# A change to a kernel

A Trainium2 kernel in raw Bass. Each change is traced through the code before it is run; then its result is given, and at the end why.

## The inputs

From the reference program:

~~~python
kernel_name = 'mk_xattn_ffn_d2_seqx_r2_98ad44'
~~~

The reference program's inputs, by name, type and shape:

~~~text
x: float32 [4, 1024, 512]
ctx_1024: float32 [4, 64, 512]
mask_BxS2_bf1: bool [4, 64]
L0_ffn_rhs: float32 [512, 512]
L1_xattn_Wq: float32 [512, 1024]
L1_xattn_Wk: float32 [512, 1024]
L1_xattn_Wv: float32 [512, 1024]
L1_xattn_Wo: float32 [1024, 512]
L1_xattn_inv_temp: float32 [16]
L1_ffn_router_w: float32 [2, 8, 512]
L1_ffn_router_b: float32 [2, 8]
L1_ffn_expert_w: float32 [2, 8, 512, 512]
L1_ffn_expert_b: float32 [2, 8, 512]
~~~

## The kernel

This version passes the check below. Parts that the changes do not touch are left out, as marked.

~~~python
import concourse.bass as bass
from concourse import mybir
from contextlib import ExitStack
P = 128
BATCH, SEQ, D = 4, 1024, 512
KV = 64
HEADS, DH = 16, 64
TOPK = 32
EXPERTS, LAYERS, CHOICES = 8, 2, 2
TOKENS = BATCH * SEQ
TILES = TOKENS // P
TPB = SEQ // P
DC = D // P
PAIRS = HEADS // 2
G = 2
GROUPS = TILES // G
GPB = GROUPS // BATCH
SLOTS = (CHOICES * TOKENS + EXPERTS * (P - 1)) // P
TOKEN_ZERO = TOKENS // 2
LN_EPS = 1e-5
NORM_EPS = 1e-8
# ... lines 22 to 24 left out
TAKEN = -3.4e38
# ... lines 26 to 35 left out
def wait_for(eng, sem, count):
    eng.wait_ge(sem, count)
    if not isinstance(count, int):
        eng.sem_inc(HELD["waited"], 1)
def free_slot(eng, released, t, depth, per=1):
    if not isinstance(t, int) or t >= depth:
        wait_for(eng, released, (t - depth + 1) * per)
def pipeline(eng, count, stages, slots=2):
    stages = [(stage[0], stage[1], stage[2] if len(stage) > 2 else count) for stage in stages]
    cuts = sorted({cut for lag, _, steps in stages for cut in (lag, min(lag + slots, lag + steps), lag + steps)})
    for a, b in zip(cuts, cuts[1:]):
        live = [(lag, stage) for lag, stage, steps in stages if lag <= a < lag + steps]
        def window(w, place):
            for lag, stage in live:
                stage(w - lag, (place - lag) % slots)
        looped = (b - a) // slots * slots if all(a - lag >= slots for lag, _ in live) else 0
        if looped >= 2 * slots:
            with eng.Fori(0, looped // slots) as body:
                for n in range(slots):
                    window(body * slots + (a + n), a + n)
            a += looped
        for w in range(a, b):
            window(w, w)
def build(nc, x, ctxT, ctx, mask, rhs, WqT, Wk, Wv, Wo, inv_temp, rwT, rb, ewT, eb, out):
    top = ExitStack()
    with top:
        def scope(recycle=False):
# ... lines 63 to 69 left out
            def sb(name, shape, dt=fp32):
                return stack.enter_context(nc.sbuf_tensor(name, shape, dt))
            def ps(name, shape, dt=fp32):
                return stack.enter_context(nc.psum_tensor(name, shape, dt))
            def sem(name):
                if not recycle:
                    return stack.enter_context(nc.semaphore(name))
                used.append(nc.alloc_semaphore(name))
                return used[-1]
            return stack, sb, ps, sem
        keep, sb, ps, sem = scope()
        top.enter_context(keep)
        X = sb("X", [P, TILES, D])
# ... lines 83 to 85 left out
        maskrow = sb("maskrow", [1, BATCH, HEADS // 2, KV], bf16)
# ... lines 87 to 89 left out
        made = nc.dram_tensor("made", (SLOTS * P, D), fp32, kind="Internal").ap()
        constants(nc, scope, ident, identb, mhalf, onesrow, maskrow, mask)
        attention, asb, _, _ = scope()
        with attention:
            KT = asb("KT", [P, PAIRS, BATCH * KV])
            VT = asb("VT", [P, PAIRS, BATCH * KV])
            wq = asb("wq", [P, DC, D], bf16)
            wscale = asb("wscale", [P, D])
            phase_a(nc, scope, X, x, ctxT, ctx, ident, mhalf, KT, VT, Wk, Wv, inv_temp, rhs, wq, wscale)
            phase_b(nc, scope, X, wq, wscale, identb, mhalf)
            phase_c(nc, scope, X, KT, VT, WqT, Wo, ident, mhalf, maskrow, onesrow)
        routing, rsb, _, _ = scope()
        with routing:
            R = Routing(rsb)
            W = rsb("expert_W", [P, EXPERTS, DC, D])
            for layer in range(LAYERS):
                route(nc, scope, R, layer, X, W, ident, mhalf, rwT, rb, ewT, hidden, made)
                experts(nc, scope, R, layer, W, ident, eb, hidden, made)
            combine(nc, scope, R, X, made, out)
def constants(nc, scope, ident, identb, mhalf, onesrow, maskrow, mask):
    stack, sb, ps, sem = scope()
    with stack:
        m8 = sb("m8", [1, BATCH, KV], u8)
# ... lines 113 to 117 left out
        def _(sp):
            sp.dma_start(m8[0:1, :, :], mask.rearrange("(o b) s -> o b s", o=1)).then_inc(mask_in, 16)
            sp.wait_ge(mask_in, 16)
# ... lines 121 to 131 left out
        def _(dve):
            dve.wait_ge(mask_in, 16)
            for n in range(HEADS // 2):
                dve.tensor_scalar(maskrow[0:1, :, n, :], m8[0:1, :, :], 1.0, -MASKED, ALU.subtract, ALU.mult)
def rstd_steps(pool, rstd, nmr, mv, mhalf, chain, base, done):
    pool.tensor_scalar(rstd, mv[:, :, 1], LN_EPS, None, ALU.add).then_inc(chain, 1)
    pool.tensor_scalar(nmr, mv[:, :, 0], -1.0, None, ALU.mult).then_inc(chain, 1)
# ... lines 139 to 141 left out
    pool.tensor_tensor(nmr, nmr, rstd, ALU.mult).then_inc(done, 1)
def phase_a(nc, scope, X, x, ctxT, ctx, ident, mhalf, KT, VT, Wk, Wv, inv_temp, rhs, wq, wscale):
    stack, sb, ps, sem = scope()
    with stack:
        DEEP = 4
        cT = sb("a_cT", [P, DC, BATCH * KV])
        cn = sb("a_cn", [KV, BATCH, D])
# ... lines 149 to 155 left out
        probs = sb("a_probs", [P, DEEP, G, KV])
        Z = sb("a_Z", [P, DEEP, G])
        rZ = sb("a_rZ", [P, DEEP, G])
        pT = sb("a_pT", [KV, DEEP, G, P])
        wk = sb("a_wk", [P, DC, HEADS * DH])
        wv = sb("a_wv", [P, DC, HEADS * DH])
        it = sb("a_it", [P, PAIRS])
# ... lines 163 to 173 left out
        c_in = sem("a_c_in")
        x_in = [sem(f"a_x_in{n}") for n in range(DEEP)]
# ... lines 176 to 193 left out
        it_in = sem("a_it_in")
        it_done = sem("a_it_done")
        k_mm = sem("a_k_mm")
        v_mm = sem("a_v_mm")
        k_out = sem("a_k_out")
        v_out = sem("a_v_out")
        w_chain = sem("a_w_chain")
        wabs_done = sem("a_wabs_done")
        wmax_done = sem("a_wmax_done")
        block = stack.enter_context(nc.Block())
        xv = x.rearrange("(t p) d -> p t d", p=P)
        S = psS[:, 0:G * KV].rearrange("p (g s) -> p g s", g=G)
# ... lines 206 to 214 stand in the diff
            pipeline(sp, GROUPS, [(0, load)], DEEP)
        AT = 3
        WT = 9
        @block.vector
        def _(dve):
            def stats(i, s):
                wait_for(dve, x_in[s], (i // DEEP + 1) * 16)
                free_slot(dve, rstd_done, i, DEEP)
                for g in range(G):
                    last = dve.bn_stats(bn[:, s, g, :], X[:, i * G + g, :])
                last.then_inc(bn_done, 1)
                wait_for(dve, bn_done, i + 1)
                for g in range(G):
                    last = dve.bn_aggr(mv[:, s, g, :], bn[:, s, g, :])
                last.then_inc(mv_done, 1)
            def row_max(i, s):
                wait_for(dve, s_mm, i + 1)
                free_slot(dve, p_done, i, DEEP)
                dve.tensor_reduce(nmax[:, s, :], S, AX.X, ALU.max, negate=True).then_inc(nmax_done, 1)
            def inverse(i, s):
                wait_for(dve, p_done, i + 1)
                free_slot(dve, x_done, i, DEEP)
                dve.reciprocal(rZ[:, s, :], Z[:, s, :]).then_inc(rZ_done, 1)
            def residual(i, s):
                wait_for(dve, o_mm, i + 1)
                wait_for(dve, rZ_done, i + 1)
                for g in range(G):
                    xt = X[:, i * G + g, :]
                    last = dve.scalar_tensor_tensor(xt, psO[:, g, :], rZ[:, s, g:g + 1], xt, ALU.mult, ALU.add)
                last.then_inc(x_done, 1)
            def copy_V(p, s):
                wait_for(dve, v_mm, p + 1)
                dve.tensor_copy(VT[:, bass.ds(p, 1), :].rearrange("p o n -> p (o n)"),
                                psV[:, 0:BATCH * KV]).then_inc(v_out, 1)
            def quantize_rhs(n, s):
                if n == 0:
                    dve.wait_ge(w_in, 16)
                    dve.tensor_reduce(wabs[:, :], w[:, :, :].rearrange("p k n -> p n k"), AX.X, ALU.max,
                                      apply_absolute_value=True).then_inc(wabs_done, 1)
                if n == 1:
                    dve.wait_ge(wmax_done, 1)
                    dve.tensor_scalar(wscale[:, :], wmax[:, :], 1e-12, 1.0 / INT8_MAX, ALU.max,
                                      ALU.mult).then_inc(w_chain, 1)
                    dve.wait_ge(w_chain, 1)
                    dve.reciprocal(winv[:, :], wscale[:, :]).then_inc(w_chain, 1)
                if n == 2:
                    dve.wait_ge(w_chain, 2)
                    for k in range(DC):
                        dve.tensor_tensor(w[:, k, :], w[:, k, :], winv[:, :], ALU.mult).then_inc(w_chain, 1)
# ... lines 264 to 273 left out
            dve.tensor_scalar(it8[:, :], it[:, :], DH ** -0.5, None, ALU.mult).then_inc(it_done, 1)
            pipeline(dve, GROUPS, [(4, row_max), (0, stats), (5, inverse), (6, residual), (AT, copy_V, PAIRS),
                                   (WT, quantize_rhs, 6)], DEEP)
        @block.gpsimd
        def _(pool):
            def rstds(i, s):
# ... lines 280 to 286 left out
            pipeline(pool, GROUPS, [(0, rstds), (WT, reduce_rhs, 1)], DEEP)
        @block.scalar
        def _(act):
            def norm(i, s):
                wait_for(act, rstd_done, i + 1)
                free_slot(act, yT_mm, i, 2)
                for g in range(G):
                    last = act.activation(y[:, s % 2, g, :], X[:, i * G + g, :], ACT.Identity,
                                          bias=nmr[:, s, g:g + 1], scale=rstd[:, s, g:g + 1])
                last.then_inc(y_done, 1)
            def copy_yT(i, s):
                wait_for(act, yT_mm, i + 1)
                free_slot(act, s_mm, i, 2)
                act.activation(yT[:, s % 2, :, :, :], psT[:, :, :, :], ACT.Copy).then_inc(yT_done, 1)
            def exps(i, s):
                wait_for(act, nmax_done, i + 1)
                free_slot(act, pT_mm, i, DEEP)
                free_slot(act, rZ_done, i, DEEP)
                for g in range(G):
                    last = act.activation(probs[:, s, g, :], S[:, g, :], ACT.Exp, bias=nmax[:, s, g:g + 1],
                                          accum_out=Z[:, s, g:g + 1])
                last.then_inc(p_done, 1)
            def copy_pT(i, s):
                wait_for(act, pT_mm, i + 1)
                free_slot(act, o_mm, i, DEEP)
                act.activation(pT[:, s, :, :], PT, ACT.Copy).then_inc(pT_done, 1)
            def copy_K(p, s):
                wait_for(act, k_mm, p + 1)
# ... lines 315 to 320 stand in the diff
            act.wait_ge(it_done, 1)
            pipeline(act, GROUPS, [(1, norm), (2, copy_yT), (4, exps), (5, copy_pT), (AT, copy_K, PAIRS)], DEEP)
        @block.tensor
        def _(pe):
            pe.wait_ge(c_in, 32)
            def transpose_y(i, s):
                wait_for(pe, y_done, i + 1)
                free_slot(pe, yT_done, i, 1)
                for g in range(G):
                    for k in range(DC):
                        mm = pe.transpose(psT[:, g, k, :], y[:, s % 2, g, k * P:(k + 1) * P], ident[:, :])
                mm.then_inc(yT_mm, 1)
            def scores(i, s):
                wait_for(pe, yT_done, i + 1)
                free_slot(pe, p_done, i, 1)
                for g in range(G):
                    for k in range(DC):
                        mm = pe.matmul(S[:, g, :], yT[:, s % 2, g, k, :],
                                       cT[:, k, bass.ds((i // GPB) * KV, KV)], start=(k == 0), stop=(k == DC - 1))
# ... lines 340 to 352 left out
            def keys_values(p, s):
                for weights, acc, loaded, done, released in ((wk, psK, wk_in, k_mm, k_out), (wv, psV, wv_in, v_mm, v_out)):
                    if isinstance(p, int) and p == 0:
                        pe.wait_ge(loaded, 16)
                    free_slot(pe, released, p, 1)
                    for k in range(DC):
                        mm = pe.matmul(acc[:, 0:BATCH * KV], weights[:, k, p * P:(p + 1) * P], cT[:, k, :],
                                       start=(k == 0), stop=(k == DC - 1))
                    mm.then_inc(done, 1)
            pipeline(pe, GROUPS, [(2, transpose_y), (5, transpose_p), (6, values), (3, scores), (AT, keys_values, PAIRS)],
                     DEEP)
def phase_b(nc, scope, X, wq, wscale, identb, mhalf):
    stack, sb, ps, sem = scope()
    with stack:
# ... lines 367 to 398 left out
        def _(dve):
            dve.memset(minus_round[:, :], -ROUND).then_inc(constant, 1)
            def stats(i, s):
                free_slot(dve, rstd_done, i, DEEP)
                for g in range(G):
                    last = dve.bn_stats(bn[:, s, g, :], X[:, i * G + g, :])
                last.then_inc(bn_done, 1)
                wait_for(dve, bn_done, i + 1)
                for g in range(G):
                    last = dve.bn_aggr(mv[:, s, g, :], bn[:, s, g, :])
                last.then_inc(mv_done, 1)
            def quantize(i, s):
                wait_for(dve, y_done, i + 1)
                dve.tensor_reduce(amax[:, s, :], y[:, s, :, :], AX.X, ALU.max,
                                  apply_absolute_value=True).then_inc(sc_chain, 1)
                wait_for(dve, sc_chain, i * 4 + 1)
                dve.tensor_scalar(scale[:, i % (2 * DEEP), :], amax[:, s, :], 1e-12, 1.0 / INT8_MAX, ALU.max,
                                  ALU.mult).then_inc(sc_chain, 1)
# ... lines 417 to 419 left out
                for g in range(G):
                    yt = y[:, s, g, :]
                    last = dve.tensor_scalar(yt, yt, inv[:, s, g:g + 1], INT8_MAX, ALU.mult, ALU.min)
                last.then_inc(sc_chain, 1)
# ... lines 424 to 426 left out
            def rescale(i, s):
                wait_for(dve, o_mm, i + 1)
                free_slot(dve, x_done, i, 2)
                for g in range(G):
                    last = dve.scalar_tensor_tensor(delta[:, s % 2, g, :], psO[:, s % 2, g, :],
                                                    scale[:, i % (2 * DEEP), g:g + 1], wscale[:, :], ALU.mult, ALU.mult)
                last.then_inc(d_done, 1)
            pipeline(dve, GROUPS, [(0, stats), (5, rescale), (2, quantize)], DEEP)
        @block.gpsimd
        def _(pool):
            def rstds(i, s):
# ... lines 438 to 441 left out
            def residual(i, s):
                wait_for(pool, d_done, i + 1)
                xt = X[:, bass.ds(i * G, G), :]
                pool.tensor_tensor(xt, delta[:, s % 2, :, :], xt, ALU.add).then_inc(x_done, 1)
            pipeline(pool, GROUPS, [(6, residual), (0, rstds)], DEEP)
        @block.scalar
        def _(act):
            def norm(i, s):
                wait_for(act, rstd_done, i + 1)
                free_slot(act, q_done, i, DEEP)
                for g in range(G):
                    last = act.activation(y[:, s, g, :], X[:, i * G + g, :], ACT.Identity,
                                          bias=nmr[:, s, g:g + 1], scale=rstd[:, s, g:g + 1])
                last.then_inc(y_done, 1)
# ... lines 456 to 460 left out
            def copy_qT(i, s):
                wait_for(act, qT_mm, i + 1)
                free_slot(act, o_mm, i, 2)
                act.activation(qT[:, s % 2, :, :, :], psT[:, s % 2, :, :, :], ACT.Copy).then_inc(qT_done, 1)
            act.wait_ge(constant, 1)
            pipeline(act, GROUPS, [(1, norm), (4, copy_qT), (3, unround)], DEEP)
        @block.tensor
        def _(pe):
# ... lines 469 to 483 left out
            pipeline(pe, GROUPS, [(4, transpose_q), (4, product)], DEEP)
def phase_c(nc, scope, X, KT, VT, WqT, Wo, ident, mhalf, maskrow, onesrow):
    stack, sb, ps, sem = scope()
    with stack:
        HK = KV // 2
        M = sb("c_M", [P, 2, DC, HEADS * KV])
# ... lines 490 to 493 left out
        wo = sb("c_wo", [P, 2, D])
        bn = sb("c_bn", [P, 2, 1, 6])
        mv = sb("c_mv", [P, 2, 1, 2])
        rstd = sb("c_rstd", [P, 2, 1])
        nmr = sb("c_nmr", [P, 2, 1])
        y = sb("c_y", [P, D])
        yT = sb("c_yT", [P, 2, DC, P])
        S = sb("c_S", [P, 2, HEADS, KV])
        nmax = sb("c_nmax", [P, HEADS])
        SN = sb("c_SN", [P, HEADS, HK])
        W = sb("c_W", [P, 2, HEADS, HK])
        top = sb("c_top", [P, 2, HEADS, HK // 2 + 1])
# ... lines 506 to 512 stand in the diff
        aT = sb("c_aT", [P, PAIRS, P])
        psY = ps("c_psY", [P, DC, P])
        psS = ps("c_psS", [P, HEADS, KV])
        psA = ps("c_psA", [P, PAIRS, P])
        psO = ps("c_psO", [P, D])
        psM = ps("c_psM", [P, DC, P])
        psU = ps("c_psU", [P, D])
        wq_in = [sem(f"c_wq_in{n}") for n in range(2)]
        wo_in = [sem(f"c_wo_in{n}") for n in range(2)]
        blocks_zero = sem("c_blocks_zero")
        kb_done = sem("c_kb_done")
        vb_done = sem("c_vb_done")
        m_mm = sem("c_m_mm")
        m_done = sem("c_m_done")
        u_mm = sem("c_u_mm")
        u_done = sem("c_u_done")
        bn_done = sem("c_bn_done")
        mv_done = sem("c_mv_done")
        chain = sem("c_chain")
        rstd_done = sem("c_rstd_done")
        y_done = sem("c_y_done")
        yT_mm = sem("c_yT_mm")
        yT_done = sem("c_yT_done")
        s_mm = sem("c_s_mm")
        s_done = sem("c_s_done")
# ... lines 538 to 543 stand in the diff
        rden_done = sem("c_rden_done")
        a_done = sem("c_a_done")
        aT_mm = sem("c_aT_mm")
        aT_done = sem("c_aT_done")
        o_mm = sem("c_o_mm")
        x_done = sem("c_x_done")
        block = stack.enter_context(nc.Block())
        HALF = HEADS // 2
        STEPS = 11
        PREPS = BATCH * PAIRS
        @block.sync
        def _(sp):
            def load_wq(u, s):
                free_slot(sp, m_mm, u, 2)
                sp.dma_start(wq[:, s, :], WqT[bass.ds((u % PAIRS) * P, P), :]).then_inc(wq_in[s], 16)
            def load_wo(u, s):
                free_slot(sp, u_mm, u, 2)
                sp.dma_start(wo[:, s, :], Wo[bass.ds((u % PAIRS) * P, P), :]).then_inc(wo_in[s], 16)
            pipeline(sp, PREPS, [(-8, load_wq), (-5, load_wo)])
        @block.vector
        def _(dve):
            def stats(t, s):
                free_slot(dve, rstd_done, t, 2)
                dve.bn_stats(bn[:, s, 0, :], X[:, t, :]).then_inc(bn_done, 1)
                wait_for(dve, bn_done, t + 1)
                dve.bn_aggr(mv[:, s, 0, :], bn[:, s, 0, :]).then_inc(mv_done, 1)
            def residual(t, s):
                wait_for(dve, o_mm, t + 1)
                dve.tensor_tensor(X[:, t, :], psO[:, :], X[:, t, :], ALU.add).then_inc(x_done, 1)
            def eights(first, step):
                for n in range(2):
                    wait_for(dve, topk, first + 2 * step + n + 2)
                    for h in range(HEADS):
                        at = n + 8 * (step // 2)
                        eight = top[:, n, h, at:at + 8]
                        if step == 1:
                            last = dve.match_replace(W[:, n, h, :], eight, W[:, n, h, :], TAKEN)
                        else:
                            last = dve.max(eight, W[:, n, h, :])
                    last.then_inc(topk, 1)
            def pair(t, s):
                first = t * STEPS
                wait_for(dve, s_done, t + 1)
                free_slot(dve, e_done, t, 1)
                low, neg_high = S[:, s, :, 0:HK], SN[:, :, :]
                dve.scalar_tensor_tensor(W[:, 0, :, :], low, -1.0, neg_high, ALU.mult, ALU.min).then_inc(topk, 1)
                dve.scalar_tensor_tensor(W[:, 1, :, :], neg_high, -1.0, low, ALU.mult, ALU.min).then_inc(topk, 1)
                wait_for(dve, topk, first + 1)
                dve.tensor_reduce(nmax[:, :], W[:, 0, :, :], AX.X, ALU.min).then_inc(topk, 1)
                eights(first, 0)
            def select(t, s):
                first = t * STEPS
                eights(first, 1)
                eights(first, 2)
                wait_for(dve, topk, first + 9)
                dve.scalar_tensor_tensor(cut[:, :, :], top[:, 0, :, :], -1.0, top[:, 1, :, :], ALU.mult,
# ... lines 600 to 614 stand in the diff
                dve.reciprocal(rden[:, :], den[:, :]).then_inc(rden_done, 1)
# ... lines 616 to 622 stand in the diff
                wait_for(pool, mv_done, t + 1)
                free_slot(pool, y_done, t, 2)
                rstd_steps(pool, rstd[:, s, :], nmr[:, s, :], mv[:, s, :, :], mhalf[:, 0:1],
                           chain, t * 3, rstd_done)
# ... lines 627 to 642 stand in the diff
                wait_for(act, rstd_done, t + 1)
                free_slot(act, yT_mm, t, 1)
                act.activation(y[:, :], X[:, t, :], ACT.Identity, bias=nmr[:, s, :],
                               scale=rstd[:, s, :]).then_inc(y_done, 1)
            def copy_yT(t, s):
                wait_for(act, yT_mm, t + 1)
                free_slot(act, s_mm, t, 2)
                act.activation(yT[:, s, :, :], psY[:, :, :], ACT.Copy).then_inc(yT_done, 1)
            def copy_M(u, s):
                wait_for(act, m_mm, u + 1)
                act.activation(M[:, (u // PAIRS) % 2, :, bass.ds((u % PAIRS) * P, P)], psM[:, :, :],
                               ACT.Copy).then_inc(m_done, 1)
            def copy_U(u, s):
                wait_for(act, u_mm, u + 1)
# ... lines 657 to 675 stand in the diff
                act.activation(S[:, s, :, :], psS[:, :, :], ACT.Copy).then_inc(s_done, 1)
            def spread(u, s, T, B, used, done):
                free_slot(act, used, u, 2)
                for h in range(2):
                    at = slice(h * DH, (h + 1) * DH)
                    last = act.activation(B[at, s, at], T[at, u % PAIRS, bass.ds((u // PAIRS) * KV, KV)],
                                          ACT.Copy)
                last.then_inc(done, 1)
            def spread_K(u, s):
                spread(u, s, KT, KB, m_mm, kb_done)
# ... lines 686 to 692 stand in the diff
            def scores(t, s):
                wait_for(pe, yT_done, t + 1)
                wait_for(pe, m_done, (t // TPB) * PAIRS + PAIRS)
                free_slot(pe, s_done, t, 1)
                for n in range(2):
                    half = psS[:, n * HALF:(n + 1) * HALF, :]
                    pe.matmul(half, onesrow[:, :], maskrow[:, t // TPB, :, :], start=True, stop=False)
                    for k in range(DC):
                        mm = pe.matmul(half, yT[:, s, k, :], M[:, (t // TPB) % 2, k, n * 512:(n + 1) * 512],
                                       start=False, stop=(k == DC - 1))
                mm.then_inc(s_mm, 1)
            def make_M(u, s):
# ... lines 705 to 722 left out
            def transpose_a(t, s):
                wait_for(pe, a_done, t + 1)
                free_slot(pe, aT_done, t, 1)
                a = E[:, s, :, :].rearrange("p h s -> p (h s)")
# ... lines 727 to 737 left out
            pipeline(pe, TILES, [(5, transpose_a), (2, scores), (5, values), (1, transpose_y), (-7, make_M),
                                 (-4, make_U)])
class Routing:
    def __init__(self, sb):
# ... lines 742 to 744 left out
        self.follows = sb("r_follows", [P, EXPERTS, TILES])
        self.token = sb("r_token", [P, TILES])
        self.lane = sb("r_lane", [P, P], fp16)
        self.first = sb("r_first", [P, SLOTS], fp16)
        self.pos = sb("r_pos", [P, TILES, CHOICES], u32)
        self.tokens = sb("r_tokens", [P, SLOTS], u32)
        self.expert_of = sb("r_expert_of", [1, SLOTS], i32)
def gather_rows(pool, done, R, t, s, idx, picked, rows, made):
    pool.tensor_copy(idx[:, s, :, :], R.pos[:, bass.ds(t * G, G), :]).then_inc(picked, 1)
    wait_for(pool, picked, t + 1)
    for g in range(G):
        for c in range(CHOICES):
            pool.indirect_dma_start(rows[:, s, g, c, :], None, made,
                                    bass.IndirectOffsetOnAxis(ap=idx[:, s, g, c:c + 1], axis=0)).then_inc(done[s], 16)
def route(nc, scope, R, layer, X, W, ident, mhalf, rwT, rb, ewT, hidden, made):
    stack, sb, ps, sem = scope(recycle=True)
    with stack:
        L = f"r{layer}_"
        DEEP = 4
        PICKS = TILES * CHOICES
        CHUNK = 8
        CHUNKS = PICKS // CHUNK
# ... lines 767 to 769 left out
        rows = sb(L + "rows", [P, DEEP, G, CHOICES, D])
        h = rows[:, :, :, 0, :]
        hT = sb(L + "hT", [P, 2, G, DC, P])
        logits = sb(L + "logits", [P, TILES, EXPERTS])
        best = sb(L + "best", [P, TILES, 8])
        which = sb(L + "which", [P, TILES, 8], u32)
        whichf = sb(L + "whichf", [P, TILES, CHOICES])
        hot = sb(L + "hot", [P, TILES, CHOICES, EXPERTS])
        chosen = sb(L + "chosen", [P, TILES, EXPERTS], bf16)
        perm = sb(L + "perm", [P, EXPERTS, TILES])
        upto = sb(L + "upto", [P, EXPERTS, TILES])
        row = sb(L + "row", [P, TILES, EXPERTS])
# ... lines 782 to 787 left out
        past = sb(L + "past", [1, SLOTS, EXPERTS])
        npast = sb(L + "npast", [1, SLOTS])
# ... lines 790 to 792 left out
        tile_f = sb(L + "tile_f", [P, PICKS])
        lane_hot = sb(L + "lane_hot", [P, 2, CHUNK, P], fp16)
        slot_hot = sb(L + "slot_hot", [P, 2, CHUNK, SLOTS], fp16)
        slot_tok = sb(L + "slot_tok", [P, 2, CHUNK, SLOTS], fp16)
# ... lines 797 to 799 left out
        psR = ps(L + "psR", [P, 2, TILES * EXPERTS])
        psI = ps(L + "psI", [P, 512])
        made_const = sem(L + "const")
        w_in = sem(L + "w_in")
        W_in = sem(L + "W_in")
        h_done = sem(L + "h_done")
        h_out = [sem(L + f"h_out{n}") for n in range(DEEP)]
        hT_mm = sem(L + "hT_mm")
        hT_done = sem(L + "hT_done")
        l_mm = sem(L + "l_mm")
        l_done = sem(L + "l_done")
        turned = sem(L + "turned")
        top = sem(L + "top")
# ... lines 813 to 818 stand in the diff
        LT = psE[0:EXPERTS, 0:G * P].rearrange("e (g p) -> e g p", g=G)
        RW = psR[:, 0, :].rearrange("p (t e) -> p t e", t=TILES)
        NT = psR[:, 1, :].rearrange("p (t e) -> p t e", t=TILES)
        if layer == 0:
            bn = sb(L + "bn", [P, DEEP, G, 6])
            mv = sb(L + "mv", [P, DEEP, G, 2])
            rstd = sb(L + "rstd", [P, DEEP, G])
            nmr = sb(L + "nmr", [P, DEEP, G])
            bn_done = sem(L + "bn_done")
            mv_done = sem(L + "mv_done")
            chain = sem(L + "rstd_chain")
            rstd_done = sem(L + "rstd_done")
        else:
            idx = sb(L + "idx", [P, DEEP, G, CHOICES], u32)
# ... lines 833 to 836 left out
        def free_rows(eng, i, s):
            free_slot(eng, hT_mm, i, DEEP)
            if not isinstance(i, int) or i >= DEEP:
                wait_for(eng, h_out[s], (i // DEEP) * 16)
        @block.sync
        def _(sp):
            sp.dma_start(rw[:, :, :], rwT[layer].rearrange("(k p) e -> p k e", p=P)).then_inc(w_in, 16)
            sp.dma_start(rbc[:, :], rb[layer:layer + 1, :].rearrange("o e -> e o")).then_inc(w_in, 16)
            def store_h(i, s):
                wait_for(sp, h_done, i + 1)
                sp.dma_start(hv[:, bass.ds(i * G, G), :], h[:, s, :, :]).then_inc(h_out[s], 16)
            def load_W(i, s):
                if s % 2 == 0:
                    e = i // 2
                    sp.dma_start(W[:, bass.ds(e, 1), :, :],
                                 ewT[layer][bass.ds(e, 1), :, :].rearrange("e (k p) n -> p e k n", p=P)).then_inc(W_in, 16)
            pipeline(sp, GROUPS, [(0, store_h), (0, load_W)], DEEP)
            for n in range(DEEP):
                sp.wait_ge(h_out[n], GROUPS // DEEP * 16)
            sp.wait_ge(W_in, EXPERTS * 16)
        @block.vector
        def _(dve):
            def stats(i, s):
                free_slot(dve, rstd_done, i, DEEP)
                for g in range(G):
                    last = dve.bn_stats(bn[:, s, g, :], X[:, i * G + g, :])
                last.then_inc(bn_done, 1)
                wait_for(dve, bn_done, i + 1)
                for g in range(G):
                    last = dve.bn_aggr(mv[:, s, g, :], bn[:, s, g, :])
                last.then_inc(mv_done, 1)
            def add_outputs(i, s):
                wait_for(dve, rows_in[s], (i // DEEP + 1) * (G * CHOICES * 16))
                dve.tensor_tensor(h[:, s, :, :], rows[:, s, :, 0, :], rows[:, s, :, 1, :], ALU.add).then_inc(h_done, 1)
            def spread(values, shape, axis):
                return values.unsqueeze(axis).to_broadcast(shape)
            dve.memset(one[:, :], 1.0).then_inc(c, 1)
            pipeline(dve, GROUPS, [(0, stats if layer == 0 else add_outputs)], DEEP)
# ... lines 875 to 877 left out
            for t in range(TILES):
                last = dve.max(best[:, t, :], logits[:, t, :])
            last.then_inc(top, 1)
            dve.wait_ge(top, 2)
            for t in range(TILES):
                last = dve.max_index(which[:, t, :], best[:, t, :], logits[:, t, :])
            last.then_inc(top, 1)
            dve.wait_ge(top, 3)
            dve.tensor_copy(whichf[:, :, :], which[:, :, 0:CHOICES]).then_inc(top, 1)
            dve.wait_ge(top, 4)
            shape = [P, PICKS, EXPERTS]
            dve.tensor_tensor(hot[:, :, :, :].rearrange("p t c e -> p (t c) e"), spread(R.eid[:, :], shape, 1),
                              spread(whichf[:, :, :].rearrange("p t c -> p (t c)"), shape, 2),
                              ALU.is_equal).then_inc(top, 1)
# ... lines 892 to 896 left out
            dve.tensor_tensor_scan(upto[:, :, :].rearrange("p e t -> p (e t)"),
                                   R.follows[:, :, :].rearrange("p e t -> p (e t)"),
                                   perm[:, :, :].rearrange("p e t -> p (e t)"), 0.0, ALU.mult, ALU.add).then_inc(c, 1)
            dve.wait_ge(c, 3)
            dve.tensor_scalar(n_pad[:, :], upto[:, :, TILES - 1], float(P - 1), None, ALU.add).then_inc(c, 1)
# ... lines 902 to 907 left out
            dve.tensor_tensor_scan(ends[:, :], one[:, :], filled[:, :], 0.0, ALU.mult, ALU.add).then_inc(c, 1)
            dve.wait_ge(c, 8)
            dve.tensor_tensor(starts[:, :], ends[:, :], filled[:, :], ALU.subtract).then_inc(c, 1)
            shape = [1, SLOTS, EXPERTS]
            dve.tensor_tensor(past[:, :, :], spread(ends[0:1, :], shape, 1), spread(R.first[0:1, :], shape, 2),
                              ALU.is_le).then_inc(c, 1)
            dve.wait_ge(c, 9)
            dve.tensor_tensor(perm[:, :, :], perm[:, :, :], spread(starts[:, :], [P, EXPERTS, TILES], 2),
# ... lines 916 to 919 left out
            for n in range(CHOICES):
                dve.tensor_tensor(hot[:, :, n, :], hot[:, :, n, :], row[:, :, :], ALU.mult).then_inc(c, 1)
            dve.wait_ge(c, 12 + CHOICES)
            dve.tensor_reduce(rowf[:, :], hot[:, :, :, :].rearrange("p t c e -> p (t c) e"), AX.X, ALU.add).then_inc(c, 1)
            dve.wait_ge(c, 13 + CHOICES)
            dve.tensor_copy(R.pos[:, :, :].rearrange("p t c -> p (t c)"), rowf[:, :]).then_inc(c, 1)
            dve.wait_ge(c, 14 + CHOICES)
            dve.tensor_scalar(lane_i[:, :], R.pos[:, :, :].rearrange("p t c -> p (t c)"), P - 1, None,
                              ALU.bitwise_and).then_inc(c, 1)
            dve.wait_ge(c, 15 + CHOICES)
            dve.tensor_copy(lane_f[:, :], lane_i[:, :]).then_inc(c, 1)
            dve.wait_ge(c, 16 + CHOICES)
            dve.tensor_tensor(tile_f[:, :], rowf[:, :], lane_f[:, :], ALU.subtract).then_inc(c, 1)
            dve.wait_ge(c, 17 + CHOICES)
            for n in range(CHUNKS):
# ... lines 935 to 950 stand in the diff
            dve.wait_ge(i_mm, CHUNKS)
            dve.tensor_scalar(R.tokens[:, :], psI[:, 0:SLOTS], float(TOKEN_ZERO), None, ALU.add)
        @block.gpsimd
        def _(pool):
            if layer == 0:
                pool.memset(R.ones[:, :], 1.0).then_inc(made_const, 1)
                pool.memset(R.follows[:, :, :], 1.0).then_inc(made_const, 1)
                for out, step, size, base, lane in ((R.eid, 1, EXPERTS, 0, 0), (R.token, P, TILES, -TOKEN_ZERO, 1),
                                                    (R.lane, 1, P, 0, 0), (R.first, P, SLOTS, 0, 0)):
                    pool.iota(out[:, :], [[step, size]], base=base, channel_multiplier=lane,
                              allow_small_or_imprecise_dtypes=True).then_inc(made_const, 1)
                pool.wait_ge(made_const, 6)
                pool.affine_select(out=R.tri[:, :], in_=R.ones[:, :], compare_op=ALU.is_gt, fill=0.0, base=0,
                                   pattern=[[1, P]], channel_multiplier=-1).then_inc(made_const, 1)
                pool.memset(R.follows[:, :, 0:1], 0.0).then_inc(made_const, 1)
            def rstds(i, s):
                wait_for(pool, mv_done, i + 1)
                free_slot(pool, h_done, i, DEEP)
                rstd_steps(pool, rstd[:, s, :], nmr[:, s, :], mv[:, s, :, :], mhalf[:, 0:G], chain, i * 3, rstd_done)
            def fetch(i, s):
# ... lines 971 to 976 stand in the diff
                wait_for(act, rstd_done, i + 1)
                free_rows(act, i, s)
                for g in range(G):
                    last = act.activation(h[:, s, g, :], X[:, i * G + g, :], ACT.Identity,
                                          bias=nmr[:, s, g:g + 1], scale=rstd[:, s, g:g + 1])
                last.then_inc(h_done, 1)
            def copy_hT(i, s):
                wait_for(act, hT_mm, i + 1)
                free_slot(act, l_mm, i, 2)
                act.activation(hT[:, s % 2, :, :, :], psT[:, s % 2, :, :, :], ACT.Copy).then_inc(hT_done, 1)
            def copy_logits(i, s):
                wait_for(act, l_mm, i + 1)
# ... lines 989 to 991 left out
            pipeline(act, GROUPS, [(1, norm), (2, copy_hT), (3, copy_logits)] if layer == 0 else
                     [(0, copy_hT), (1, copy_logits)], DEEP)
        @block.tensor
        def _(pe):
# ... lines 996 to 1008 left out
                for k in range(DC):
                    mm = pe.matmul(LT, rw[:, k, :], hT[:, s % 2, :, k, :], start=(k == 0), stop=(k == DC - 1))
                mm.then_inc(l_mm, 1)
            def turn(i, s):
                wait_for(pe, l_done, i + 1)
                for g in range(G):
                    mm = pe.matmul(psL[:, bass.ds((i * G + g) * EXPERTS, EXPERTS)], logT[:, s % 2, g, :],
                                   ident[0:EXPERTS, 0:EXPERTS], start=True, stop=True)
                mm.then_inc(turned, 1)
            pipeline(pe, GROUPS, [(0, transpose_h), (1, logit), (2, turn)], DEEP)
            pe.wait_ge(chosen_done, 1)
            marks = chosen[:, :, :].rearrange("p t e -> p (t e)")
# ... lines 1021 to 1027 stand in the diff
                mm.then_inc(i_mm, 1)
def experts(nc, scope, R, layer, W, ident, eb, hidden, made):
    stack, sb, ps, sem = scope(recycle=True)
    with stack:
        L = f"e{layer}_"
        DEEP = 4
        bias = sb(L + "bias", [P, EXPERTS, D])
        idx = sb(L + "idx", [P, DEEP], u32)
        rows = sb(L + "rows", [P, DEEP, D])
        rT = sb(L + "rT", [P, 2, DC, P])
        y = sb(L + "y", [P, DEEP, D])
        psT = ps(L + "psT", [P, 2, DC, P])
# ... lines 1040 to 1050 left out
        def _(sp):
            sp.dma_start(bias[:, :, :], eb[layer:layer + 1, :, :].to_broadcast([P, EXPERTS, D])).then_inc(bias_in, 16)
            slot = made.rearrange("(t p) d -> t p d", p=P)
            def store(t, s):
                wait_for(sp, y_done, t + 1)
                sp.dma_start(slot[bass.ds(t, 1), :, :].rearrange("o p d -> (o p) d"), y[:, s, :]).then_inc(y_out[s], 16)
            pipeline(sp, SLOTS, [(0, store)], DEEP)
            for n in range(DEEP):
                sp.wait_ge(y_out[n], (SLOTS - n + DEEP - 1) // DEEP * 16)
        @block.vector
        def _(dve):
            dve.wait_ge(bias_in, 16)
            def add_bias(t, s):
                e = dve.value_load(R.expert_of[0:1, bass.ds(t, 1)], min_val=0, max_val=EXPERTS - 1)
                wait_for(dve, o_mm, t + 1)
                if not isinstance(t, int) or t >= DEEP:
# ... lines 1067 to 1069 left out
            pipeline(dve, SLOTS, [(0, add_bias)], DEEP)
        @block.gpsimd
        def _(pool):
            def fetch(t, s):
                free_slot(pool, rT_mm, t, DEEP)
                pool.tensor_copy(idx[:, s:s + 1], R.tokens[:, bass.ds(t, 1)]).then_inc(picked, 1)
# ... lines 1076 to 1078 left out
            pipeline(pool, SLOTS, [(0, fetch)], DEEP)
        @block.scalar
        def _(act):
            def copy_rT(t, s):
                wait_for(act, rT_mm, t + 1)
                free_slot(act, o_mm, t, 2)
                act.activation(rT[:, s % 2, :, :], psT[:, s % 2, :, :], ACT.Copy).then_inc(rT_done, 1)
            pipeline(act, SLOTS, [(0, copy_rT)], DEEP)
        @block.tensor
        def _(pe):
# ... lines 1089 to 1094 left out
            def product(t, s):
                e = pe.value_load(R.expert_of[0:1, bass.ds(t, 1)], min_val=0, max_val=EXPERTS - 1)
# ... lines 1097 to 1103 left out
            pipeline(pe, SLOTS, [(0, transpose_rows), (1, product)], DEEP)
def combine(nc, scope, R, X, made, out):
    stack, sb, ps, sem = scope()
    with stack:
        DEEP = 4
        idx = sb("o_idx", [P, DEEP, G, CHOICES], u32)
        rows = sb("o_rows", [P, DEEP, G, CHOICES, D])
# ... lines 1111 to 1118 left out
        def _(pool):
            def fetch(i, s):
                if not isinstance(i, int) or i >= DEEP:
                    wait_for(pool, y_out[s], (i // DEEP) * 16)
                gather_rows(pool, rows_in, R, i, s, idx, picked, rows, made)
            pipeline(pool, GROUPS, [(0, fetch)], DEEP)
        @block.vector
        def _(dve):
            def add(i, s):
                wait_for(dve, rows_in[s], (i // DEEP + 1) * (G * CHOICES * 16))
# ... lines 1129 to 1131 left out
                dve.tensor_tensor(y, y, X[:, bass.ds(i * G, G), :], ALU.add).then_inc(y_done, 1)
            pipeline(dve, GROUPS, [(0, add)], DEEP)
        @block.sync
        def _(sp):
            def store(i, s):
                wait_for(sp, y_done, i + 1)
                sp.dma_start(ov[:, bass.ds(i * G, G), :], rows[:, s, :, 0, :]).then_inc(y_out[s], 16)
            pipeline(sp, GROUPS, [(0, store)], DEEP)
            for n in range(DEEP):
                sp.wait_ge(y_out[n], GROUPS // DEEP * 16)
def kernel(x, ctx_1024, mask_BxS2_bf1, L0_ffn_rhs, L1_xattn_Wq, L1_xattn_Wk, L1_xattn_Wv, L1_xattn_Wo,
# ... lines 1143 to 1146 left out
    ctx = np.asarray(ctx_1024).reshape(BATCH * KV, D)
# ... lines 1148 to 1165 left out
    for name, a in laid.items():
        a = np.ascontiguousarray(a)
        arrays["in_" + name] = a
        args.append(nc.dram_tensor("in_" + name, a.shape, mybir.dt.from_np(a.dtype), kind="ExternalInput").ap())
# ... lines 1170 to 1173 left out
~~~

## The check

Each version is built for the chip and then run in the instruction-level simulator with its race detector on. The run must end, and the outputs must be finite and agree with the reference within bounds. A version can fail by a data race, a semaphore race, a deadlock, NaN or inf, wrong values, a read of memory that it has not written, or a refusal by the build. The simulator fills memory that was never written with NaN and refuses most reads of bytes that still belong to an earlier tile.

## Change 1, to the kernel above

~~~diff
--- before.py
+++ after.py
@@ -206,9 +206,13 @@
         PT = psP[0:KV, 0:G * P].rearrange("p (g s) -> p g s", g=G)
         @block.sync
         def _(sp):
+            sp.dma_start(X[:, 0:G, :], xv[:, 0:G, :]).then_inc(x_in[0], 16)
             sp.dma_start(cT[:, :, :], ctxT.rearrange("(k p) n -> p k n", p=P)).then_inc(c_in, 16)
+            sp.dma_start(X[:, G:2 * G, :], xv[:, G:2 * G, :]).then_inc(x_in[1], 16)
             sp.dma_start(cn[:, :, :], ctx.rearrange("(b s) d -> s b d", b=BATCH)).then_inc(c_in, 16)
             def load(i, s):
+                if isinstance(i, int) and i < 2:
+                    return
                 if not isinstance(i, int) or i >= DEEP:
                     wait_for(sp, x_in[s], (i // DEEP) * 16)
                 sp.dma_start(X[:, bass.ds(i * G, G), :], xv[:, bass.ds(i * G, G), :]).then_inc(x_in[s], 16)
@@ -315,6 +319,7 @@
                 act.activation(KT[:, bass.ds(p, 1), :].rearrange("p o n -> p (o n)"), psK[:, 0:BATCH * KV],
                                ACT.Copy, scale=it8[:, bass.ds(p, 1)]).then_inc(k_out, 1)
             act.dma_start(it[:, :], inv_temp).then_inc(it_in, 16)
+            act.wait_ge(c_in, 16)
             act.dma_start(wk[:, :, :], Wk.rearrange("(k p) n -> p k n", p=P)).then_inc(wk_in, 16)
             act.dma_start(wv[:, :, :], Wv.rearrange("(k p) n -> p k n", p=P)).then_inc(wv_in, 16)
             act.dma_start(w[:, :, :], rhs.rearrange("(k p) n -> p k n", p=P)).then_inc(w_in, 16)
@@ -506,7 +511,7 @@
         cut = sb("c_cut", [P, HEADS, HK // 2 + 1])
         least = sb("c_least", [P, HEADS])
         E = sb("c_E", [P, 2, HEADS, KV])
-        Z = sb("c_Z", [P, HEADS])
+        Z = sb("c_Z", [P, 2, HEADS])
         kept = sb("c_kept", [P, HEADS])
         den = sb("c_den", [P, HEADS])
         rden = sb("c_rden", [P, HEADS])
@@ -538,6 +543,8 @@
         pads_done = sem("c_pads_done")
         topk = sem("c_topk")
         e_done = sem("c_e_done")
+        marked = sem("c_marked")
+        dropped = sem("c_dropped")
         kept_done = sem("c_kept_done")
         den_chain = sem("c_den_chain")
         den_done = sem("c_den_done")
@@ -600,15 +607,12 @@
                                          ALU.min).then_inc(topk, 1)
                 wait_for(dve, topk, first + 10)
                 dve.tensor_reduce(least[:, :], cut[:, :, :], AX.X, ALU.max).then_inc(topk, 1)
-            def keep_top(t, s):
+            def mark(t, s):
+                wait_for(dve, topk, (t + 1) * STEPS)
                 wait_for(dve, e_done, t + 1)
-                wait_for(dve, topk, (t + 1) * STEPS)
-                free_slot(dve, den_done, t, 1)
-                for h in range(HEADS):
-                    e = E[:, s, h, :]
-                    last = dve.scalar_tensor_tensor(e, S[:, s, h, :], least[:, h:h + 1], e,
-                                                    ALU.is_ge, ALU.mult, accum_out=kept[:, h:h + 1])
-                last.then_inc(kept_done, 1)
+                scores = S[:, s, :, :]
+                dve.tensor_tensor(scores, scores, least[:, :].unsqueeze(2).to_broadcast([P, HEADS, KV]),
+                                  ALU.is_ge).then_inc(marked, 1)
             def inverse(t, s):
                 wait_for(dve, den_done, t + 1)
                 free_slot(dve, a_done, t, 1)
@@ -616,7 +620,7 @@
             dve.memset(top[:, 0, :, HK // 2:], TAKEN).then_inc(pads_done, 1)
             dve.memset(top[:, 1, :, 0:1], -TAKEN).then_inc(pads_done, 1)
             dve.wait_ge(pads_done, 2)
-            pipeline(dve, TILES, [(0, stats), (3, pair), (6, residual), (4, inverse), (3, select), (3, keep_top)])
+            pipeline(dve, TILES, [(0, stats), (3, pair), (6, residual), (3, select), (4, inverse), (3, mark)])
         @block.gpsimd
         def _(pool):
             def rstds(t, s):
@@ -627,16 +631,20 @@
             def denominator(t, s):
                 wait_for(pool, kept_done, t + 1)
                 free_slot(pool, rden_done, t, 1)
-                pool.tensor_scalar(den[:, :], Z[:, :], NORM_EPS, None, ALU.mult).then_inc(den_chain, 1)
+                pool.tensor_scalar(den[:, :], Z[:, s, :], NORM_EPS, None, ALU.mult).then_inc(den_chain, 1)
                 wait_for(pool, den_chain, t + 1)
                 pool.tensor_tensor(den[:, :], den[:, :], kept[:, :], ALU.add).then_inc(den_done, 1)
+            def drop(t, s):
+                wait_for(pool, marked, t + 1)
+                e = E[:, s, :, :]
+                pool.tensor_tensor(e, e, S[:, s, :, :], ALU.mult).then_inc(dropped, 1)
             def normalize(t, s):
                 wait_for(pool, rden_done, t + 1)
                 e = E[:, s, :, :]
                 pool.tensor_tensor(e, e, rden[:, :].unsqueeze(2).to_broadcast([P, HEADS, KV]), ALU.mult).then_inc(a_done, 1)
             pool.memset(KB[:, :, :], 0.0).then_inc(blocks_zero, 1)
             pool.memset(VB[:, :, :], 0.0).then_inc(blocks_zero, 1)
-            pipeline(pool, TILES, [(0, rstds), (4, normalize), (3, denominator)])
+            pipeline(pool, TILES, [(0, rstds), (4, denominator), (4, normalize), (3, drop)])
         @block.scalar
         def _(act):
             def norm(t, s):
@@ -657,19 +665,26 @@
                 act.activation(U[:, (u // PAIRS) % 2, u % PAIRS, :], psU[:, :], ACT.Copy).then_inc(u_done, 1)
             def exps(t, s):
                 wait_for(act, topk, t * STEPS + 3)
-                free_slot(act, den_done, t, 1)
+                free_slot(act, den_done, t, 2)
                 free_slot(act, aT_mm, t, 2)
                 for h in range(HEADS):
                     last = act.activation(E[:, s, h, :], S[:, s, h, :], ACT.Exp, bias=nmax[:, h:h + 1],
-                                          accum_out=Z[:, h:h + 1])
+                                          accum_out=Z[:, s, h:h + 1])
                 last.then_inc(e_done, 1)
+            def sums(t, s):
+                wait_for(act, dropped, t + 1)
+                free_slot(act, den_done, t, 1)
+                for h in range(HEADS):
+                    e = E[:, s, h, :]
+                    last = act.activation(e, e, ACT.Copy, accum_out=kept[:, h:h + 1])
+                last.then_inc(kept_done, 1)
             def copy_aT(t, s):
                 wait_for(act, aT_mm, t + 1)
                 free_slot(act, o_mm, t, 1)
                 act.activation(aT[:, :, :], psA[:, :, :], ACT.Copy).then_inc(aT_done, 1)
             def copy_S(t, s):
                 wait_for(act, s_mm, t + 1)
-                free_slot(act, kept_done, t, 2)
+                free_slot(act, dropped, t, 2)
                 if not isinstance(t, int) or t >= 1:
                     wait_for(act, topk, t * STEPS - 9)
                 act.activation(SN[:, :, :], psS[:, :, HK:], ACT.Copy, scale=-1.0)
@@ -686,7 +701,7 @@
             def spread_V(u, s):
                 spread(u, s, VT, VB, u_mm, vb_done)
             act.wait_ge(blocks_zero, 2)
-            pipeline(act, TILES, [(5, copy_aT), (-8, spread_K), (-5, spread_V), (1, norm), (3, exps), (2, copy_S),
+            pipeline(act, TILES, [(5, copy_aT), (-8, spread_K), (-5, spread_V), (1, norm), (4, sums), (3, exps), (2, copy_S),
                                   (1, copy_yT), (-7, copy_M), (-4, copy_U)])
         @block.tensor
         def _(pe):
@@ -813,6 +828,8 @@
         chosen_done = sem(L + "chosen_done")
         n_mm = sem(L + "n_mm")
         c = sem(L + "chain")
+        slot_found = sem(L + "slot_found")
+        lane_done = sem(L + "lane_done")
         slot_done = sem(L + "slot_done")
         i_mm = sem(L + "i_mm")
         LG = psL[:, 0:TILES * EXPERTS].rearrange("p (t e) -> p t e", t=TILES)
@@ -935,16 +952,11 @@
                 free_slot(dve, i_mm, n, 2)
                 part = slice(n * CHUNK, (n + 1) * CHUNK)
                 shape = [P, CHUNK, SLOTS]
-                numbers = R.token[:, n * CHUNK // CHOICES:(n + 1) * CHUNK // CHOICES]
                 dve.tensor_tensor(slot_hot[:, n % 2, :, :], spread(R.first[:, :], shape, 1),
-                                  spread(tile_f[:, part], shape, 2), ALU.is_equal).then_inc(slot_done, 1)
-                dve.tensor_tensor(lane_hot[:, n % 2, :, :], spread(R.lane[:, :], [P, CHUNK, P], 1),
+                                  spread(tile_f[:, part], shape, 2), ALU.is_equal).then_inc(slot_found, 1)
+                last = dve.tensor_tensor(lane_hot[:, n % 2, :, :], spread(R.lane[:, :], [P, CHUNK, P], 1),
                                   spread(lane_f[:, part], [P, CHUNK, P], 2), ALU.is_equal)
-                dve.wait_ge(slot_done, 2 * n + 1)
-                each = [P, CHUNK // CHOICES, CHOICES, SLOTS]
-                dve.tensor_tensor(slot_tok[:, n % 2, :, :].rearrange("p (t c) s -> p t c s", c=CHOICES),
-                                  slot_hot[:, n % 2, :, :].rearrange("p (t c) s -> p t c s", c=CHOICES),
-                                  numbers.unsqueeze(2).unsqueeze(3).to_broadcast(each), ALU.mult).then_inc(slot_done, 1)
+                last.then_inc(lane_done, 1)
             dve.tensor_reduce(npast[:, :], past[:, :, :], AX.X, ALU.add).then_inc(c, 1)
             dve.wait_ge(c, 18 + CHOICES)
             dve.tensor_scalar(R.expert_of[:, :], npast[:, :], float(EXPERTS - 1), None, ALU.min)
@@ -971,6 +983,14 @@
                 free_rows(pool, i, s)
                 gather_rows(pool, rows_in, R, i, s, idx, picked, rows, made)
             pipeline(pool, GROUPS, [(0, rstds if layer == 0 else fetch)], DEEP)
+            for n in range(CHUNKS):
+                pool.wait_ge(slot_found, n + 1)
+                free_slot(pool, i_mm, n, 2)
+                each = [P, CHUNK // CHOICES, CHOICES, SLOTS]
+                numbers = R.token[:, n * CHUNK // CHOICES:(n + 1) * CHUNK // CHOICES]
+                pool.tensor_tensor(slot_tok[:, n % 2, :, :].rearrange("p (t c) s -> p t c s", c=CHOICES),
+                                   slot_hot[:, n % 2, :, :].rearrange("p (t c) s -> p t c s", c=CHOICES),
+                                   numbers.unsqueeze(2).unsqueeze(3).to_broadcast(each), ALU.mult).then_inc(slot_done, 1)
         @block.scalar
         def _(act):
             def norm(i, s):
@@ -1021,7 +1041,8 @@
             pe.matmul(psR[:, 0, :], R.tri[:, :], marks, start=True, stop=True)
             pe.matmul(psR[:, 1, :], R.ones[:, :], marks, start=True, stop=True).then_inc(n_mm, 1)
             for n in range(CHUNKS):
-                pe.wait_ge(slot_done, 2 * n + 2)
+                pe.wait_ge(slot_done, n + 1)
+                pe.wait_ge(lane_done, n + 1)
                 for i in range(CHUNK):
                     mm = pe.matmul(psI[:, 0:SLOTS], lane_hot[:, n % 2, i, :], slot_tok[:, n % 2, i, :],
                                    start=(n == 0 and i == 0), stop=(n == CHUNKS - 1 and i == CHUNK - 1))
~~~

### Trace

1. Hunks in order.
- phase_a `sync`: X groups 0 and 1 load around `cT` and `cn`; `load` returns for i < 2. Touches `x_in[0]`, `x_in[1]`, `c_in`.
- phase_a `scalar`: new `act.wait_ge(c_in, 16)` before the `wk`, `wv` and `w` DMAs.
- phase_c: `Z` becomes `[P, 2, HEADS]`; new semaphores `marked`, `dropped`.
- phase_c `vector`: `keep_top` becomes `mark`, which overwrites `S[:, s]` with 0/1; `inverse` moves after `select`.
- phase_c `gpsimd`: `denominator` reads `Z[:, s, :]` at lag 4; new `drop` at lag 3.
- phase_c `scalar`: `exps` fills `Z[:, s]`; new `sums` at lag 4 fills `kept`; `copy_S` waits on `dropped`.
- route: `slot_found` and `lane_done` added; the `slot_tok` product moves to Pool; PE waits on `slot_done` n+1 and `lane_done` n+1.

2. Does the early X load keep `x_in` counts right? Trip 0 and 1 return, but their transfers already post 16 to `x_in[0]` and `x_in[1]`. Trips 2 and 3 post to slots 2 and 3. Trip 4 waits `x_in[0]` >= 16, then posts up to 32; trip 15 waits `x_in[3]` >= 48. DVE `stats` at i waits `(i // DEEP + 1) * 16`. Loop windows start only once i >= DEEP, so the integer test is never needed on a register. The counts agree.

3. What can meet `act.wait_ge(c_in, 16)`? The sync queue issues `cT ... .then_inc(c_in, 16)`, then the X group 1 load, then `cn ... .then_inc(c_in, 16)`. No wait stands between them, so both are in flight and `c_in` ends at 32. The existing PE wait is for 32, the full total, which only both transfers together meet. The new wait is for half.
The Trainium skill's page "DMA: Bandwidth & Descriptors" says completion on one issuing queue is not FIFO, and that each of up to 16 engines posts its own +1. With two transfers on one semaphore, 16 can be reached by `cT` alone, `cn` alone, or some engines of each. A small early share of `cn` can fill the count while `cT` is unfinished.

4. Does another line settle which increments meet it? ACT's preceding line is only the `it` DMA. Nothing in the sync block waits on `c_in` between the two posts, and the X group 1 transfer does not order the two. So the 16 is ambiguous. Does wrong data follow? The lines after it load `wk`, `wv`, `w`, which do not depend on `cT`; PE still waits `c_in` >= 32 before reading `cT`. The wait only delays, so values are safe, but the wait itself is one that different increments can meet. Elsewhere the printed DMA waits are whole totals or use per-slot semaphores (`x_in`, `h_out`, `y_out`, `wq_in`). This one stays open.

5. phase_c, `mark`: are its sources complete? Per tile `topk` rises 2 + 1 + 2 in `pair`, 2 + 2 + 1 + 1 in `select`: 11 = STEPS. `mark(0)` waits 11, so `least` is written; it waits `e_done` 1, so the Exp read of `S` is over. Earlier DVE reads of `S` (`low` in `pair`) ended before `topk` reached 11. The in-place compare covers identical elements, with a broadcast `least` in SBUF: legal. Tile 31 waits 352 and 32.

6. `drop` and slot reuse. `drop(t)` waits `marked` t+1, which follows `e_done`, so E and S are settled. `copy_S(t)` waits `dropped` >= t-1; at t=2 that is 1, `drop(0)`, the last reader of S slot 0. At t=31 it is 30, covering tile 29. `sums(t)` waits `dropped` t+1, and `den_done` >= t before rewriting `kept`. In-place Copy with an accumulator uses the form `exps` already has, with SBUF operands. `exps(t)` waits `den_done` >= t-1: at t=2, tile 0's `Z` slot has been read. E slot reuse is held by `aT_mm` >= t-1. `normalize` follows `sums` through `kept_done`, `den_done`, `rden_done`.

7. Can the orders deadlock? Window 10: ACT runs `sums(6)`, `exps(7)`, `copy_S(8)`; DVE `pair(7)`, `select(7)`, `inverse(6)`, `mark(7)`; Pool `denominator(6)`, `normalize(6)`, `drop(7)`. `sums(6)` needs `drop(6)` of window 9. `denominator(6)` needs `sums(6)`; `inverse(6)` needs that; `normalize(6)` needs `inverse(6)`. `mark(7)` needs `exps(7)`, which needs `pair(7)`. `copy_S(8)` needs `topk` 79, the second op of `pair(7)`, and `dropped` 7, from window 9. `copy_aT(5)`, ahead of `sums`, needs `transpose_a(5)`, which needs `normalize(5)` of window 9. First window with `mark`, w=3: `mark(0)` needs `exps(0)` in the same window, and no `inverse` is live yet. Last, w=35: `sums(31)`, `denominator(31)`, `inverse(31)` go through. No cycle appears.

8. Values: `kept` is now the row sum of E times a 0/1 mark, the quantity that the removed `accum_out=kept` gave, and E is masked the same way. `Z` is summed before the mask, as before.

9. Route. `slot_hot[n % 2]` is written by DVE after `i_mm` >= n-1. Could Pool still be reading chunk n-2's copy? PE's `i_mm` n-1 follows `slot_done` n-1, which is Pool's chunk n-2; that orders it. Pool waits `slot_found` n+1 (n=0: 1; n=7: 8) before reading and `i_mm` >= n-1 before writing `slot_tok`. PE waits `slot_done` n+1 and `lane_done` n+1. With CHUNKS = 64/8 = 8 all end at 8. `R.token` comes from Pool's own iota, completed by `made_const` 6. Operands are SBUF only, so Pool's lack of PSUM access is no issue. Token magnitudes stay within 2048, exact in fp16. Pool's loop follows its pipeline, which does not depend on the chunks.

10. Space: `Z` grows 64 bytes per partition; the total cannot be formed, since allocation lines are left out. The semaphore recycling lines are also left out; the new route names use the same `sem`.

11. Weighing: the phase_c and route rewrites close by their counts. The remaining fault is in phase_a: `act.wait_ge(c_in, 16)` against two unordered 16-increments. It exists on every schedule, is the earliest changed wait, and corrupts no value, so a race detector's complaint about the semaphore is the forecast. The doubt is whether the detector treats two DMAs of one queue as ordered.

Verdict before the run: it fails with a semaphore race (chance of passing: 30 in 100).

### Result

The version failed with a semaphore race.

~~~text
SemaphoreRace: Activation (I-623) waits for semaphore $104 a_c_in >= 16, which can be met by SP (I-96) (incremented it to 16) and also by SP (I-98) (incremented it to 32): on hardware the wait may pass after either.
~~~

## Trying a fix

Steps 3 and 4 found this fault. The Activation wait `act.wait_ge(c_in, 16)` can be met by the SP transfer of `cT` (I-96, listed as reaching 16) or of `cn` (I-98, listed as reaching 32). A repair must count both, as the PE wait for 32 does.

~~~diff
--- before.py
+++ after.py
@@ -320,5 +320,5 @@
                                ACT.Copy, scale=it8[:, bass.ds(p, 1)]).then_inc(k_out, 1)
             act.dma_start(it[:, :], inv_temp).then_inc(it_in, 16)
-            act.wait_ge(c_in, 16)
+            act.wait_ge(c_in, 32)
             act.dma_start(wk[:, :, :], Wk.rearrange("(k p) n -> p k n", p=P)).then_inc(wk_in, 16)
             act.dma_start(wv[:, :, :], Wv.rearrange("(k p) n -> p k n", p=P)).then_inc(wv_in, 16)
~~~

Only the two SP transfers printed post to `c_in`, 16 each, so 32 needs both complete, in whatever order they land. Neither depends on ACT, so no deadlock follows, and the weight loads still start after `cT`. No semaphore or space is added. The risk is a second fault hidden behind the first: `mark`, `drop`, `sums` or the Pool `slot_tok` product, whose counts close in the printed lines. Chance of passing: 82 in 100.

The patched version passed the check.

The run confirms that asking for 32 clears the race and that the phase_c and route rewrites pass with it; the patched version was not run on a chip. The patch cures the fault but adds order: the weight loads now wait for `cn` too. "A repair must count both" is too strong: a semaphore of its own for `cn`, with `pe.wait_ge(c_in, 32)` replaced by a wait for 16 on each of the two, would leave 16 on `c_in` unambiguous and keep that overlap.

## Why change 1 failed

The deciding rule comes from the message: two increments that nothing orders against each other, or against the wait, must not both be able to meet it. Steps 3 and 4 apply it rightly. Before the change, ACT had no wait on `c_in` among the printed lines, and `pe.wait_ge(c_in, 32)` was safe because it asks for the full total.

On a chip the failing wait would do no damage to values (not run): it only holds back what ACT does after it, the `wk`, `wv` and `w` loads included, none of which reads `cT` or `cn`, and `pe` still waits for 32.

The trace in hindsight. The forecast was right, and steps 3 and 4 decided it. Recounted: `topk` rises 5 in `pair` and 6 in `select`, 11 in all, and tile 31 waits 352; `copy_S(8)` waits 79; CHUNKS is 8; the `Z` growth is 64 bytes. The doubt in step 11, whether two transfers of one queue count as ordered, is settled by the message for the increments of `c_in` by I-96 and I-98: they do not. The patched version keeps the phase_c and route edits, so the closings of steps 5 to 9 stand under this check. Step 10 left the space total and semaphore recycling to left-out lines; the patched version builds.

To carry over. When a wait is added on a semaphore that two DMA transfers increment with no wait between them, check that it asks for their full total, or give each transfer its own semaphore; a smaller count on the shared one can be met by either, even where the wait only delays later loads.
